# A change to a kernel

A Trainium2 kernel in raw Bass. Each change is traced through the code before it is run; then its result is given, and at the end why.

## The inputs

From the reference program:

~~~python
kernel_name = 'mk_adj_preln_d1_adj_r2_99bdff'
_drawn_inputs = setup_inputs
def setup_inputs(seed: int=0):
    np.random.seed(seed)
    _w = jnp.asarray
    def _rec_inputs():
        import jax
        import jax.numpy as jnp
        _gk = jax.random.key(seed)
        x = 7.22e-05 + 1 * jax.random.normal(jax.random.fold_in(_gk, 1), (16, 512, 512), jnp.float32)
        _a = jax.random.bernoulli(jax.random.fold_in(_gk, 2), 0.00390625, (16, 512, 512))
        _a = jnp.logical_or(_a, jnp.swapaxes(_a, -1, -2))
        _a = jnp.logical_or(_a, jnp.eye(512, dtype=bool))
        adj = _a.astype(jnp.int32)
        return (x, adj)
    x, adj = _rec_inputs()
    def _L0_gnn_setup():
        import jax, jax.numpy as jnp
        import numpy as np
        import math
        D_MODEL = 512
        N_HEADS = 16
        D_HEAD = D_MODEL // N_HEADS
        B, S = (4, 1024)
        key = jax.random.key(seed)
        ks = jax.random.split(key, 10)
        x = jax.random.normal(ks[0], (B, S, D_MODEL), dtype=jnp.float32)
        mask = jax.random.randint(ks[1], (B, S, S), 0, 2, dtype=jnp.int32)
        eye = jnp.eye(S, dtype=jnp.int32)[None]
        mask = jnp.maximum(mask, eye)
        std = 1.0 / math.sqrt(D_MODEL)
        Wq = jax.random.normal(ks[2], (D_MODEL, D_MODEL), dtype=jnp.float32) * std
        Wk = jax.random.normal(ks[3], (D_MODEL, D_MODEL), dtype=jnp.float32) * std
        Wv = jax.random.normal(ks[4], (D_MODEL, D_MODEL), dtype=jnp.float32) * std
        Wo = jax.random.normal(ks[5], (D_MODEL, D_MODEL), dtype=jnp.float32) * std
        bq = jnp.zeros((D_MODEL,), dtype=jnp.float32)
        bk = jnp.zeros((D_MODEL,), dtype=jnp.float32)
        bv = jnp.zeros((D_MODEL,), dtype=jnp.float32)
        bo = jnp.zeros((D_MODEL,), dtype=jnp.float32)
        return {'x': x, 'mask': mask, 'Wq': Wq, 'bq': bq, 'Wk': Wk, 'bk': bk, 'Wv': Wv, 'bv': bv, 'Wo': Wo, 'bo': bo}
    _L0_gnn_all = _L0_gnn_setup()
    _L0_gnn_in = {k: v for k, v in _L0_gnn_all.items() if k in ('Wq', 'bq', 'Wk', 'bk', 'Wv', 'bv', 'Wo', 'bo')}
    del _L0_gnn_all
    return {'x': x, 'adj': adj, 'L0_gnn_Wq': _L0_gnn_in['Wq'], 'L0_gnn_bq': _L0_gnn_in['bq'], 'L0_gnn_Wk': _L0_gnn_in['Wk'], 'L0_gnn_bk': _L0_gnn_in['bk'], 'L0_gnn_Wv': _L0_gnn_in['Wv'], 'L0_gnn_bv': _L0_gnn_in['bv'], 'L0_gnn_Wo': _L0_gnn_in['Wo'], 'L0_gnn_bo': _L0_gnn_in['bo']}
def setup_inputs(seed=0):
    import zlib
    import numpy as np
    out = dict(_drawn_inputs(seed))
    spreads = {'L0_gnn_bq': (0.0, 0.645),
     'L0_gnn_bk': (0.0, 0.8),
     'L0_gnn_bv': (0.0, 0.1),
     'L0_gnn_bo': (0.0, 0.1)}
    factors = {}
    for name, (base, spread) in spreads.items():
        noise = np.random.default_rng([zlib.crc32(name.encode()), seed]).standard_normal(out[name].shape)
        drawn = base * np.exp(spread * noise) if base else spread * noise
        out[name] = jnp.asarray(drawn.astype(out[name].dtype))
    for name, factor in factors.items():
        out[name] = (out[name] * factor).astype(out[name].dtype)
    return out
~~~

## The kernel

This version passes the check below. Parts that the changes do not touch are left out, as marked.

~~~python
from contextlib import ExitStack
import concourse.bass as bass
from concourse import mybir
ALU = mybir.AluOpType
ACT = mybir.ActivationFunctionType
F32 = mybir.dt.float32
F32R = mybir.dt.float32r
BF16 = mybir.dt.bfloat16
I32 = mybir.dt.int32
P = 128
HEADS = 16
GROUP = 4
NT = 4
# ... lines 14 to 21 stand in the diff
LN_EPS = 1e-5
STACK = 96
P_RING = 8
PRODUCTS_AT = {0: range(0, 4), 1: range(4, 8), 3: range(8, 12)}
ON_GPSIMD, LAST_ON_GPSIMD = (4, 5, 6, 12, 13, 14, 15), (4, 12)
TILES = ([("o", t) for t in range(4)]
         + [("q", 0), ("k", 0), ("v", 0), ("q", 1), ("k", 1), ("v", 1), ("q", 2), ("k", 2),
            ("v", 2), ("v", 3), ("q", 3), ("k", 3)])
QKV_TILES = [x for x in TILES if x[0] != "o"]
QK_ORDER = [x for x in TILES if x[0] in "qk"]
TURNS = {1: [("h", 0, 0)], 3: [("m", 1, -1)], 5: [("h", 1, 0)], 8: [("c", 1, -1)], 10: [("h", 2, 0)], 13: [("h", 3, 0)],
         24: [("c", 2, -1)], 40: [("c", 3, -1)], 53: [("m", 0, 0)], 56: [("c", 0, 0)]}
RING = []
for _u in range(SLOTS):
    _c = [x for x in TURNS.get(_u, ()) if x[0] == "c"]
    RING += _c + [("s", _u)] + [x for x in TURNS.get(_u, ()) if x not in _c]
# ... lines 38 to 42 left out
def attention_block(nc, x, adj, Wq, bq, Wk, bk, Wv, bv, Wo, bo, out):
    B, S, D = x.shape
    DH = D // HEADS
    SCALE = float(DH) ** -0.5
    assert S == NT * P and D == NT * P and DH * GROUP == P
# ... lines 48 to 50 left out
    with ExitStack() as ctx:
        def sb(name, shape, dt):
            return ctx.enter_context(nc.sbuf_tensor(name, shape, dt))
        def sem(name):
            return ctx.enter_context(nc.semaphore(name))
        w_hi = {n: sb(f"w{n}_hi", [P, NT, D], F32R) for n in "qkvo"}
        w_lo = {n: sb(f"w{n}_lo", [P, NT, D], F32R) for n in "qkvo"}
# ... lines 58 to 61 left out
        v_sb = sb("v_sb", [P, 6, D], F32)
        oT_hi = sb("oT_hi", [P, NT, S], F32R)
        oT_lo = sb("oT_lo", [P, NT, S], F32R)
        x_tile = sb("x_tile", [P, NT, D], F32)
# ... lines 66 to 70 left out
        part_hi = sb("part_hi", [P, 2, S], F32R)
        part_lo = sb("part_lo", [P, 2, S], F32R)
        y_tile = sb("y_tile", [P, 2, D], F32)
# ... lines 74 to 76 left out
        bo_row = sb("bo_row", [P, D], F32)
# ... lines 78 to 89 left out
        psP = ctx.enter_context(nc.psum_tensor("psP", [P, 2, S], F32))
        psO = ctx.enter_context(nc.psum_tensor("psO", [P, S], F32))
        w_in = {n: [sem(f"w{n}_in{h}") for h in range(2)] for n in "qkvo"}
        cols_in, cols_turned, cols_done = sem("cols_in"), sem("cols_turned"), sem("cols_done")
        bo_in, ones_done = sem("bo_in"), sem("ones_done")
        w_hi_done = {n: sem(f"w{n}_hi_done") for n in "qkvo"}
        w_lo_done = {n: [sem(f"w{n}_lo_done{h}") for h in range(2)] for n in "qkvo"}
        ones_set = sem("ones_set")
        last_y_in = [sem("last_y_in2"), sem("last_y_in3")]
        ident_done = sem("ident_done")
        x_in = [sem(f"x_in{t}") for t in range(NT)]
        adj_in, first_adj_in = sem("adj_in"), [sem(f"first_adj_in{t}") for t in range(NT)]
        y_in = [sem("y_in0"), sem("y_in1")]
        y_out = [sem("y_out0"), sem("y_out1")]
        stack_in = {"q": sem("q_stack_in"), "k": sem("k_stack_in")}
        c_in = sem("c_in")
        stats_done, aggr_done = sem("stats_done"), sem("aggr_done")
        var_done, rstd_done, norm_done = sem("var_done"), sem("rstd_done"), sem("norm_done")
        h_turned, h_hi_done, h_lo_done = sem("h_turned"), sem("h_hi_done"), sem("h_lo_done")
        bias_done = sem("bias_done")
        m_turned, bias_k_done, m_done = sem("m_turned"), sem("bias_k_done"), sem("m_done")
        qkv_done, out_done = sem("qkv_done"), sem("out_done")
        qk_hi_done, qk_lo_done = sem("qk_hi_done"), sem("qk_lo_done")
        v_done = sem("v_done")
        scores1, masked_max, exp1_done = sem("scores1"), sem("masked_max"), sem("exp1_done")
        ln_done, c_sum_done, c_hi_done, c_lo_done = sem("ln_done"), sem("c_sum_done"), sem("c_hi_done"), sem("c_lo_done")
        c_turned, c_rows_done = sem("c_turned"), sem("c_rows_done")
        scores2, exp2_done = sem("scores2"), sem("exp2_done")
        vector_masked, gpsimd_masked = sem("vector_masked"), sem("gpsimd_masked")
        pv_done, o_hi_done, o_lo_done = sem("pv_done"), sem("o_hi_done"), sem("o_lo_done")
        y_plus_bo, y_done = sem("y_plus_bo"), sem("y_done")
        w_staged = {"q": probs[:, 0:4, :], "k": probs[:, 4:8, :], "v": v_sb[:, 2:6, :], "o": probs[:, 0:4, :]}
        LAST = B - 1
        last_turn_bank = (B * len(RING) + RING.index(("c", 3, -1))) % 3
        last_out = [psP[:, 0, :], psP[:, 1, :]] + [ps1[:, i, :] for i in range(3) if i != last_turn_bank]
        def x_view(b, t):
            return x_tile[:, t, :]
        def x_landed(b, t):
            return x_in[t], 16 * (b + 1)
        def adj_view(b, t):
            if b == 0 and t > 0:
                return keep_k[:, t - 1, :] if t < 3 else y_tile[:, 0, :].bitcast(I32)
            return adj_tile[:]
        def adj_landed(b, t):
# ... lines 134 to 140 stand in the diff
        def qkv_before(b, kind, n):
            return 12 * b + QKV_TILES.index((kind, n))
        def have(b):
            return 0 <= b < B
        def due(count):
            return max(count, 0)
        def pass1(k, u):
            return (k, u - S1_AT) if u >= S1_AT else (k - 1, u + SLOTS - S1_AT)
        def bank1(k, item):
            if k == 0 and item[0] == "h":
                return ps1[:, item[1] % 3, :]
            return ps1[:, (k * len(RING) + RING.index(item)) % 3, :]
# ... lines 153 to 163 left out
        def load_stack(queue, b, i, pieces=("hi0", "lo", "hi1")):
            if not have(b):
                return
            kind, g = QK_ORDER[i]
            stack = q_stack if kind == "q" else k_stack
            lo_row = 64 if kind == "q" else 32
            hi_rows = [r for r in (0, 32, 64) if r != lo_row]
            queue.wait_ge(scores2, due(64 * (b - 1) + 16 * (g + 1)))
# ... lines 172 to 184 stand in the diff
            for k in range(first, B + 2):
                step(k, k % 2)
        block = ctx.enter_context(nc.Block())
        @block.sync
        def _(sp):
            def load_x(b, t):
                if have(b):
                    row = 4 * b + t
                    sp.wait_ge(h_turned, due(4 * (b - 1) + t + 1))
                    sp.dma_start(x_view(b, t), x_rows[bass.ds(row, 1)].rearrange("a p d -> (a p) d")
                                 ).then_inc(x_landed(b, t)[0], 16)
            def load_adj(b, t):
                if have(b):
                    row = 4 * b + t
                    if b > 0:
                        sp.wait_ge(bias_done, 4 * b + t)
                    sp.dma_start(adj_view(b, t), adj_rows[bass.ds(row, 1)].rearrange("a p d -> (a p) d")
                                 ).then_inc(adj_landed(b, t)[0], 16)
            def load_y(b, t):
                if have(b):
                    row = 4 * b + t
                    if b == LAST and t >= 2:
                        sp.wait_ge(h_turned, 4 * B)
                    else:
                        sp.wait_ge(y_out[t % 2], due(16 * (2 * b + t // 2)))
                    sp.dma_start(y_view(b, t), x_rows[bass.ds(row, 1)].rearrange("a p d -> (a p) d")
                                 ).then_inc(last_y_in[t - 2] if b == LAST and t >= 2 else y_in[t % 2], 16)
            def store_y(b, t):
                if have(b):
                    row = 4 * b + t
                    sp.wait_ge(y_done, due(4 * b + t + 1))
                    sp.dma_start(out_rows[bass.ds(row, 1)].rearrange("a p d -> (a p) d"), y_view(b, t)
                                 ).then_inc(y_out[t % 2], 16)
            def load_weight(n, w):
                if n == "o":
                    sp.wait_ge(w_lo_done["q"][0], 1)
                    sp.wait_ge(w_lo_done["q"][1], 1)
                for h in range(2):
                    sp.dma_start(w_staged[n][:, 2 * h:2 * h + 2, :], w.rearrange("(t p) d -> p t d", p=P)[:, 2 * h:2 * h + 2, :]
                                 ).then_inc(w_in[n][h], 16)
            def load_ones(g):
                sp.wait_ge(ones_set, 1)
                sp.dma_start(k_stack[STACK:STACK + 2, g].bitcast(F32), oT_hi[0:2].bitcast(F32)).then_inc(ones_done, 16)
# ... lines 228 to 233 stand in the diff
                    if u in (44, 46): load_y(k - 1, (u - 44) // 2)
# ... lines 235 to 242 stand in the diff
                load_x(0, t)
            load_weight("q", Wq)
            load_weight("k", Wk)
            for g in range(NT):
                load_ones(g)
            load_weight("v", Wv)
            for t in range(NT):
# ... lines 250 to 257 stand in the diff
        @block.gpsimd
        def _(pool):
            nc.gpsimd.memset(ident[:], 0.0).then_inc(ident_done, 1)
            nc.gpsimd.memset(minus_half, -0.5).then_inc(ident_done, 1)
            pool.wait_ge(ident_done, 2)
            nc.gpsimd.affine_select(out=ident[:], in_=ident[:], compare_op=ALU.not_equal, fill=1.0, base=0,
                                    pattern=[[-1, P]], channel_multiplier=1).then_inc(ident_done, 1)
            def form_rstd(b, t):
                if have(b):
                    pool.wait_ge(aggr_done, due(4 * b + t + 1))
                    nc.gpsimd.tensor_scalar(mean_var[:, t % 2, 1:2], mean_var[:, t % 2, 1:2], LN_EPS, None, ALU.add
# ... lines 269 to 272 left out
            def add_bo(b, t):
                if have(b):
# ... lines 275 to 280 left out
                    nc.gpsimd.tensor_tensor(y_view(b, t), y_view(b, t), bo_row[:], ALU.add
                                            ).then_inc(y_plus_bo, 1)
            def split_lo(n):
                for h in range(2):
                    pool.wait_ge(w_hi_done[n], h + 1)
                    part = slice(2 * h, 2 * h + 2)
                    nc.gpsimd.tensor_tensor(w_lo[n][:, part, :], w_staged[n][:, part, :], w_hi[n][:, part, :].bitcast(F32), ALU.subtract
                                            ).then_inc(w_lo_done[n][h], 1)
            def mask(b, n):
                kt = n % 16 // 4
                if n < 16 and n % 4 == 0:
                    pool.wait_ge(m_done, due(2 * b + kt // 2 + 1))
                pool.wait_ge(exp2_done, due(64 * b + n + 1))
                bits = probs[:, n % P_RING, :].bitcast(I32)
                nc.gpsimd.tensor_tensor(bits, bits, keep_k[:, kt // 2, :], ALU.mult).then_inc(gpsimd_masked, 1)
# ... lines 296 to 302 stand in the diff
                    b, n = pass2(k, u)
                    if have(b) and on_gpsimd(b, n):
                        mask(b, n)
                    if u == 8 and k - 2 != LAST: add_bo(k - 2, 2)
                    if u == 12 and k - 2 != LAST: add_bo(k - 2, 3)
                    if u == 46: add_bo(k - 1, 0)
                    if u == 54: add_bo(k - 1, 1)
                    if u in (54, 55) and k - 1 == LAST: add_bo(LAST, u - 52)
            pool.wait_ge(ident_done, 3)
            nc.gpsimd.memset(oT_hi[0:2].bitcast(F32), 1.0).then_inc(ones_set, 1)
            pool.wait_ge(ones_set, 1)
            for t in range(NT):
                form_rstd(0, t)
            pool.wait_ge(rstd_done, 4)
            blocks(step, first=0)
        @block.scalar
# ... lines 319 to 326 stand in the diff
                    for part in range(2):
                        act.dma_start(q_stack[STACK + part:STACK + part + 1, g, :, :].rearrange("a j (t q) -> a (j t) q", q=P).bitcast(F32),
                                      c_rows[16 * part:16 * part + 16, :].bitcast(F32)).then_inc(c_in, 16)
            nc.scalar.preload_act_table_set("natural_log_exp_and_others")
            for i, vector in enumerate((bq, bk, bv)):
                act.dma_start(c_rows[NT * i:NT * i + NT, :].bitcast(F32), vector.rearrange("(t p) -> t p", p=P)).then_inc(cols_in, 16)
            def split_weight(n, h):
                act.wait_ge(w_in[n][h], 16)
                part = slice(2 * h, 2 * h + 2)
                nc.scalar.activation(w_hi[n][:, part, :], w_staged[n][:, part, :], ACT.Identity).then_inc(w_hi_done[n], 1)
# ... lines 337 to 350 stand in the diff
                                act.wait_ge(w_lo_done[n][1], 1)
                    b, n = pass1(k, u - 1) if u else pass1(k - 1, SLOTS - 1)
                    if have(b):
                        g, qt, j = n // 16, n % 16 // 4, n % 4
                        col = 4 * j + qt
                        act.wait_ge(masked_max, due(64 * b + n + 1))
                        if n % 16 == 0:
                            act.wait_ge(ln_done, due(4 * b + g))
                        item = bank1(k if u else k - 1, ("s", (u - 1) % SLOTS))
                        nc.scalar.activation(item, item, ACT.Exp, scale=-1.0,
                                             bias=neg_max[:, g % 2, col:col + 1],
                                             accum_out=exp_sum[:, col:col + 1]).then_inc(exp1_done, 1)
                        if n % 16 == 15:
                            act.wait_ge(exp1_done, due(64 * b + n + 1))
                            act.wait_ge(c_lo_done, due(4 * b + g))
                            nc.scalar.activation(c_all[:], exp_sum[:], ACT.Ln).then_inc(ln_done, 1)
                    if u in O_HI_AT and have(k - 1):
                        g = O_HI_AT[u]
# ... lines 369 to 376 stand in the diff
                    if u % 4 == 0:
                        T = (u // 4 - 1) % 16
                        kind, n, b = tile_at(k if u else k - 1, T) or (None, None, None)
# ... lines 380 to 390 stand in the diff
                            nc.scalar.activation(v_sb[:, (4 * b + n) % 6, :], psP[:, T % 2, :], ACT.Identity).then_inc(v_done, 1)
                    b, n = pass2(k, u)
                    if have(b):
                        if n % 4 == 0:
                            act.wait_ge(pv_done, due(16 * b + n // 4 - 1))
# ... lines 396 to 405 stand in the diff
                                act.wait_ge(qkv_done, due(12 * k))
                            nc.scalar.activation(hT_hi[:, :, P * n:P * n + P], bank1(k, (kind, n, rel)).rearrange("p (t q) -> p t q", q=P),
                                                 ACT.Relu).then_inc(h_hi_done, 1)
                        if kind == "m" and have(k + rel):
                            b = k + rel
                            act.wait_ge(m_turned, due(2 * b + n + 1))
                            turned = bank1(k, (kind, n, rel)).bitcast(BF16)
                            act.wait_ge(vector_masked, due(vector_before(64 * (b - 1) + 48 + 8 * n + 8)))
                            nc.scalar.activation(bias_k[:, n, :], turned[:, 0:S], ACT.Identity).then_inc(bias_k_done, 1)
                            act.wait_ge(gpsimd_masked, due(gpsimd_before(64 * (b - 1) + 48 + 8 * n + 8)))
                            nc.scalar.activation(keep_k[:, n, :], turned[:, S:2 * S], ACT.Identity,
                                                 scale=-1.0 / MASKED, bias=1.0).then_inc(m_done, 1)
            blocks(step, first=0)
        @block.vector
# ... lines 420 to 427 stand in the diff
                    dve.wait_ge(aggr_done, due(4 * b + t))
                    nc.vector.bn_stats(stats[:], x_view(b, t)).then_inc(stats_done, 1)
                    dve.wait_ge(norm_done, due(4 * b + t - 1))
                    dve.wait_ge(stats_done, due(4 * b + t + 1))
                    nc.vector.bn_aggr(mean_var[:, t % 2, :], stats[:]).then_inc(aggr_done, 1)
            def normalise(b, t):
                if have(b):
                    dve.wait_ge(rstd_done, due(4 * b + t + 1))
                    nc.vector.tensor_scalar(x_view(b, t), x_view(b, t), mean_var[:, t % 2, 0:1],
                                            rstd[:, t % 2, :], ALU.subtract, ALU.mult).then_inc(norm_done, 1)
            def form_bias(b, t):
                if have(b):
# ... lines 440 to 444 left out
            def form_c(b, g):
                dve.wait_ge(ln_done, due(4 * b + g + 1))
                nc.vector.tensor_tensor(c_all[:], neg_max[:, g % 2, :], c_all[:], ALU.subtract).then_inc(c_sum_done, 1)
# ... lines 448 to 451 left out
                nc.vector.scalar_tensor_tensor(out=c_parts[:, 1, :], in0=c_all[:], scalar=1.0 / SCALE,
                                               in1=c_parts[:, 0, :].bitcast(F32), op0=ALU.mult, op1=ALU.subtract
                                               ).then_inc(c_lo_done, 1)
            def take_turn(k, kind, n, rel):
                b = k + rel
                if not have(b):
                    return
                if kind == "h":
                    dve.wait_ge(h_hi_done, due(4 * b + n + 1))
                    nc.vector.scalar_tensor_tensor(
                        out=hT_lo[:, :, P * n:P * n + P], in0=bank1(k, (kind, n, rel)).rearrange("p (t q) -> p t q", q=P), scalar=0.0,
                        in1=hT_hi[:, :, P * n:P * n + P].bitcast(F32), op0=ALU.max, op1=ALU.subtract
                    ).then_inc(h_lo_done, 1)
                elif kind == "c":
                    dve.wait_ge(c_turned, due(4 * b + n + 1))
                    dve.wait_ge(c_in, due(32 * (4 * b + n)))
                    nc.vector.tensor_copy(c_rows[:], bank1(k, (kind, n, rel))[0:32, 0:P]).then_inc(c_rows_done, 1)
            def split_lo(n, h):
                dve.wait_ge(w_hi_done[n], h + 1)
                part = slice(2 * h, 2 * h + 2)
                nc.vector.tensor_tensor(w_lo[n][:, part, :], w_staged[n][:, part, :], w_hi[n][:, part, :].bitcast(F32), ALU.subtract
                                        ).then_inc(w_lo_done[n][h], 1)
            def step(k, parity):
# ... lines 475 to 485 stand in the diff
                    if have(b):
                        g, qt, j = n // 16, n % 16 // 4, n % 4
                        col = 4 * j + qt
                        if g == 0 and j == 0:
                            dve.wait_ge(bias_done, due(4 * b + qt + 1))
                        dve.wait_ge(scores1, due(64 * b + n + 1))
                        nc.vector.tensor_tensor_reduce(bank1(k, ("s", u)), bank1(k, ("s", u)), bias_q[:, qt, :], -SCALE, 3.0e38,
                                                       ALU.add, ALU.min, neg_max[:, g % 2, col:col + 1]
                                                       ).then_inc(masked_max, 1)
                    b, n = pass2(k, u - 1) if u else pass2(k - 1, SLOTS - 1)
                    if have(b) and not on_gpsimd(b, n):
                        kt = n % 16 // 4
                        if n < 16 and kt % 2 == 0:
                            dve.wait_ge(bias_k_done, due(2 * b + kt // 2 + 1))
                        elif n < 16:
                            dve.wait_ge(m_done, due(2 * b + kt // 2 + 1))
                        dve.wait_ge(exp2_done, due(64 * b + n + 1))
                        tile = probs[:, n % P_RING, :]
                        if kt % 2 == 0:
                            nc.vector.scalar_tensor_tensor(out=tile, in0=bias_k[:, kt // 2, :], scalar=-MASKED, in1=tile,
                                                           op0=ALU.add, op1=ALU.min).then_inc(vector_masked, 1)
                        else:
                            nc.vector.scalar_tensor_tensor(out=tile, in0=keep_k[:, kt // 2, :], scalar=-MASKED, in1=tile,
                                                           op0=ALU.mult, op1=ALU.min).then_inc(vector_masked, 1)
                    if u in C_AT:
# ... lines 511 to 521 stand in the diff
                                                           in1=oT_hi[:, g, half].bitcast(F32), op0=ALU.add, op1=ALU.subtract
                                                           ).then_inc(o_lo_done, 1)
                    if u % 4 == 1 and u != 17 or u == 18:
                        T = (u // 4 - 1) % 16
                        done = tile_at(k if u >= 4 else k - 1, T)
                        if k - 2 == LAST and T < NT:
                            done = ("o", T, LAST)
                        kind, n, b = done or (None, None, None)
                        if kind == "o":
                            dve.wait_ge(out_done, due(4 * b + n + 1))
                            dve.wait_ge(y_plus_bo, due(4 * b + n + 1))
                            nc.vector.tensor_tensor(y_view(b, n), last_out[n] if b == LAST else psP[:, T % 2, :], y_view(b, n), ALU.add
                                                    ).then_inc(y_done, 1)
                        elif kind == "v" and (b == 0 or n >= 2):
                            dve.wait_ge(qkv_done, due(qkv_before(b, kind, n) + 1))
                            dve.wait_ge(pv_done, due(16 * (b - 1) + 12 + n - 1))
                            nc.vector.tensor_copy(v_sb[:, (4 * b + n) % 6, :], psP[:, T % 2, :]).then_inc(v_done, 1)
                        elif kind in ("q", "k"):
# ... lines 540 to 548 stand in the diff
                    at = STATS_AT if k else FIRST_STATS_AT
                    if u in at: ln_stats(k + 1, at.index(u))
                    at = NORM_AT if k else FIRST_NORM_AT
                    if u in at: normalise(k + 1, at.index(u))
            ln_stats(0, 0)
            ln_stats(0, 1)
            normalise(0, 0)
            ln_stats(0, 2)
            normalise(0, 1)
# ... lines 558 to 561 left out
        def _(pe):
            def wait_tile_out(k, T):
                while tile_at(k, T) is None:
                    k, T = (k, T - 2) if T >= 2 else (k - 1, T + 14)
                    if k < 0:
                        return
                kind, n, b = tile_at(k, T)
# ... lines 569 to 572 left out
                else:
                    i = QK_ORDER.index((kind, n))
                    pe.wait_ge(qk_hi_done, due(8 * b + i + 1))
                    pe.wait_ge(qk_lo_done, due(8 * b + i + 1))
            def wait_bank1(k, item):
# ... lines 578 to 582 left out
                at = k * len(RING) + RING.index(item) - 3
                while at >= 0:
                    kb, i = divmod(at, len(RING))
                    at -= 3
                    if RING[i][0] == "s":
                        b, n = pass1(kb, RING[i][1])
                        if have(b):
# ... lines 590 to 592 left out
                    kind, n, rel = RING[i]
                    b = kb + rel
                    if not have(b):
# ... lines 596 to 604 left out
            def three_products(acc, w_h, w_l, m_h, m_l, kt):
                nc.tensor.matmul(acc, w_h, m_h, start=(kt == 0), stop=False)
                nc.tensor.matmul(acc, w_h, m_l, start=False, stop=False)
                return nc.tensor.matmul(acc, w_l, m_h, start=False, stop=(kt == NT - 1))
            def project(k, u):
                T = u // 4
                if tile_at(k, T) is None or u % 4 not in PRODUCTS_AT:
                    return
                for i in PRODUCTS_AT[u % 4]:
                    product(k, T, i // 3, i % 3)
            def product(k, T, kt, i):
# ... lines 616 to 625 stand in the diff
                    pe.wait_ge(o_lo_done, due(4 * b + kt + 1))
                acc = psP[:, T % 2, :]
                rows = slice(P * n, P * n + P)
                if kind in "qk":
                    w_h, w_l, m_h, m_l = w_hi[kind][:, kt, rows], w_lo[kind][:, kt, rows], hT_hi[:, kt, :], hT_lo[:, kt, :]
                elif kind == "v":
                    w_h, w_l, m_h, m_l = hT_hi[:, kt, rows], hT_lo[:, kt, rows], w_hi["v"][:, kt, :], w_lo["v"][:, kt, :]
                else:
                    w_h, w_l, m_h, m_l = oT_hi[:, kt, rows], oT_lo[:, kt, rows], w_hi["o"][:, kt, :], w_lo["o"][:, kt, :]
                last = nc.tensor.matmul(acc, w_l if i == 2 else w_h, m_l if i == 1 else m_h,
                                        start=(kt == 0 and i == 0), stop=(kt == NT - 1 and i == 2))
                if kt == NT - 1 and i == 2:
                    last.then_inc(out_done if kind == "o" else qkv_done, 1)
            def turn(k, kind, n, rel):
                b = k + rel
                if not have(b):
                    return
                bank = bank1(k, (kind, n, rel))
                wait_bank1(k, (kind, n, rel))
# ... lines 645 to 660 left out
            def project_last(g, n):
# ... lines 662 to 667 left out
                    pe.wait_ge(exp1_done, 64 * B)
                rows = slice(P * n, P * n + P)
                last = three_products(last_out[n], oT_hi[:, g, rows], oT_lo[:, g, rows], w_hi["o"][:, g, :], w_lo["o"][:, g, :], g)
                if g == NT - 1:
                    last.then_inc(out_done, 1)
            def step(k, parity):
                for u in range(SLOTS):
                    if k == B and u in LAST_OUT_AT:
# ... lines 676 to 686 stand in the diff
                    if have(b):
                        g, qt, j = n // 16, n % 16 // 4, n % 4
                        if n % 16 == 0:
                            pe.wait_ge(stack_in["q"], due(192 * (4 * b + g + 1)))
                            pe.wait_ge(stack_in["k"], due(192 * (4 * b + g + 1)))
                        wait_bank1(k, ("s", u))
                        nc.tensor.matmul(bank1(k, ("s", u)), q_stack[0:STACK, g, j, P * qt:P * qt + P],
                                         k_stack[0:STACK, g, j, :], start=True, stop=True).then_inc(scores1, 1)
                    b, n = pass2(k, u)
                    if have(b):
                        g, kt, j = n // 16, n % 16 // 4, n % 4
                        if n % 16 == 0:
                            pe.wait_ge(c_in, due(32 * (4 * b + g + 1)))
                        if b == 0 and n == 0:
                            pe.wait_ge(ones_done, 16 * NT)
                            pe.wait_ge(cols_done, 1)
                        pe.wait_ge(exp2_done, due(64 * b + n - 1))
                        nc.tensor.matmul(ps2[:, n % 2, :], k_stack[:, g, j, P * kt:P * kt + P], q_stack[:, g, j, :],
                                         start=True, stop=True).then_inc(scores2, 1)
                    project(k, u)
                    if u % 4 == 2 and have(k - 1):
                        b, n = k - 1, u // 4
                        g, kt = n // 4, n % 4
                        if kt == 0:
                            pe.wait_ge(o_hi_done, due(4 * b + g))
                            pe.wait_ge(o_lo_done, due(4 * b + g))
                        if g == 0:
                            pe.wait_ge(v_done, due(4 * b + kt + 1))
                        pe.wait_ge(exp2_done, due(64 * b + 4 * n + 4))
                        pe.wait_ge(vector_masked, due(vector_before(64 * b + 4 * n + 4)))
                        pe.wait_ge(gpsimd_masked, due(gpsimd_before(64 * b + 4 * n + 4)))
                        for j in range(GROUP):
                            at = DH * (GROUP * g + j)
# ... lines 720 to 726 stand in the diff
            blocks(step, first=0)
_INS = ['x', 'adj', 'L0_gnn_Wq', 'L0_gnn_bq', 'L0_gnn_Wk', 'L0_gnn_bk', 'L0_gnn_Wv', 'L0_gnn_bv', 'L0_gnn_Wo', 'L0_gnn_bo']
def kernel(**inputs):
    import numpy as _np
    import concourse.bacc as _bacc
    from concourse import mybir as _mybir
    from concourse.bass_utils import run_bass_kernel_spmd as _run
    nc = _bacc.Bacc("TRN2", target_bir_lowering=False, num_devices=1, dynamic_dma_scratch_size=256)
# ... lines 735 to 743 left out
~~~

## The check

Each version is built for the chip and then run in the instruction-level simulator with its race detector on. The run must end, and the outputs must be finite and agree with the reference within bounds. A version can fail by a data race, a semaphore race, a deadlock, NaN or inf, wrong values, a read of memory that it has not written, or a refusal by the build. The simulator fills memory that was never written with NaN and refuses most reads of bytes that still belong to an earlier tile.

## Change 1, to the kernel above

~~~diff
--- before.py
+++ after.py
@@ -14,8 +14,8 @@
 SLOTS = 64
 S1_AT, S2_AT = 35, 60
 ADJ_AT = (17, 24, 30, 36)
-FIRST_BIAS_AT = (26, 29, 31, 33)
-FIRST_STATS_AT, FIRST_NORM_AT = (20, 22, 25, 28), (22, 25, 28, 30)
+FIRST_BIAS_AT = (26, 27, 28, 30)
+FIRST_STATS_AT, FIRST_NORM_AT = (18, 20, 22, 24), (20, 22, 24, 26)
 BIAS_AT = (24, 30, 36, 46)
 STATS_AT, RSTD_AT, NORM_AT = (26, 35, 46, 55), (28, 37, 47, 56), (30, 43, 50, 60)
 MASKED = -2.0 ** 100
@@ -134,7 +134,20 @@
             return (adj_in, 16 * (4 * b + t - 3)) if b else (first_adj_in[t], 16)
         def y_view(b, t):
             return x_tile[:, t, :] if b == LAST and t >= 2 else y_tile[:, t % 2, :]
+        def turns(k, u):
+            if k == 0:
+                return [x for x in TURNS.get(u, ()) if x[0] != "h"] + ([("h", u // 2, 0)] if u in (1, 3, 5, 7) else [])
+            return TURNS.get(u, ())
+        def part_of(b, i):
+            return (oT_hi[:, i % 4, :], oT_lo[:, i % 4, :]) if b == 0 else (part_hi[:, i % 2, :], part_lo[:, i % 2, :])
+        def part_user_before(b, i):
+            if b < 2:
+                ring = 2 * (2 - b)
+                return (b, i - ring) if i >= ring else None
+            return (b, i - 2) if i >= 2 else (b - 1, i + 6)
         def tile_at(k, T):
+            if k == 0:
+                return QKV_TILES[T - 3] + (0,) if 3 <= T < 15 else None
             kind, n = TILES[T]
             b = k - 2 if kind == "o" else k
             return (kind, n, b) if have(b) and (kind != "o" or b != LAST) else None
@@ -172,13 +185,13 @@
             for piece in pieces:
                 if piece == "lo":
                     queue.wait_ge(qk_lo_done, due(8 * b + i + 1))
-                    row, part = lo_row, part_lo
+                    row, part = lo_row, part_of(b, i)[1]
                 else:
                     queue.wait_ge(qk_hi_done, due(8 * b + i + 1))
-                    row, part = hi_rows[int(piece[2])], part_hi
+                    row, part = hi_rows[int(piece[2])], part_of(b, i)[0]
                 for j in range(GROUP):
                     queue.dma_start(stack[row:row + 32, g, j, :].bitcast(F32),
-                                    part[32 * j:32 * j + 32, i % 2, :].bitcast(F32)).then_inc(stack_in[kind], 16)
+                                    part[32 * j:32 * j + 32, :].bitcast(F32)).then_inc(stack_in[kind], 16)
         def halves(b, g):
             return [slice(0, S // 2), slice(S // 2, S)] if (b, g) == (LAST, NT - 1) else [slice(0, S)]
         def blocks(step, first):
@@ -228,6 +241,9 @@
             def step(k, parity):
                 for u in range(SLOTS):
                     if u in (12, 14, 16, 18) and k > 0: load_x(k + 1, (u - 12) // 2)
+                    if k == 0 and u == 34: load_weight("o", Wo)
+                    if k == 0 and u == 47:
+                        sp.dma_start(bo_row[:], bo.rearrange("(a d) -> a d", a=1).to_broadcast([P, D])).then_inc(bo_in, 16)
                     if u in ADJ_AT and k: load_adj(k, ADJ_AT.index(u))
                     if u < 20 and u % 4 == 1 and u >= 5: store_y(k - 2, (u - 5) // 4)
                     if u in (7, 11) and k - 2 != LAST: load_y(k - 2, (u + 1) // 4)
@@ -235,8 +251,8 @@
                     if u in (48, 50) and k - 1 == LAST: load_y(LAST, (u - 44) // 2)
                     if u % 4 == 1:
                         done = tile_at(k, u // 4 - 1) if u >= 4 else tile_at(k - 1, 15)
-                        if done == ("k", 0, 0):
-                            load_stack(sp, 0, QK_ORDER.index(("k", 0)), ("lo",))
+                        if done in (("k", 0, 0), ("q", 1, 0)):
+                            load_stack(sp, 0, QK_ORDER.index(done[:2]), ("lo",))
                         elif done and done[0] in "qk":
                             load_stack(sp, done[2], QK_ORDER.index(done[:2]))
             for t in range(NT):
@@ -250,8 +266,6 @@
                 load_x(1, t)
             for t in range(NT):
                 load_adj(0, t)
-            load_weight("o", Wo)
-            sp.dma_start(bo_row[:], bo.rearrange("(a d) -> a d", a=1).to_broadcast([P, D])).then_inc(bo_in, 16)
             blocks(step, first=0)
             for s in y_out:
                 sp.wait_ge(s, 16 * 2 * B)
@@ -296,7 +310,7 @@
             def step(k, parity):
                 for u in range(SLOTS):
                     if k == 0 and u == 8: split_lo("q")
-                    if k == 0 and u == 46: split_lo("o")
+                    if k == 0 and u == 49: split_lo("o")
                     at = RSTD_AT if k else FIRST_STATS_AT
                     if u in at: form_rstd(k + 1, at.index(u))
                     if k == 1 and u == 46: pool.wait_ge(bo_in, 16)
@@ -319,8 +333,7 @@
         def _(act):
             def wait_stack_loaded(k, i):
                 kind, n = QK_ORDER[i]
-                if have(k):
-                    act.wait_ge(stack_in[kind], due(192 * (4 * k + n + 1)))
+                act.wait_ge(stack_in[kind], 192 * (4 * k + n + 1))
             def load_c(b, g):
                 if have(b):
                     act.wait_ge(c_rows_done, due(4 * b + g + 1))
@@ -337,14 +350,14 @@
             def step(k, parity):
                 for u in range(SLOTS):
                     if k == 0:
-                        if u in (3, 12): split_weight("q", u // 12)
-                        if u in (14, 15): split_weight("k", u - 14)
-                        if u in (16, 17): split_weight("v", u - 16)
-                        if u == 18:
+                        if u in (4, 8): split_weight("q", u // 8)
+                        if u in (9, 10): split_weight("k", u - 9)
+                        if u == 11:
                             act.wait_ge(cols_turned, 1)
                             nc.scalar.activation(cols[:, 0:3 * NT], ps2[:, 0, 0:3 * NT], ACT.Identity).then_inc(cols_done, 1)
                             act.wait_ge(cols_done, 1)
-                        if u in (42, 44): split_weight("o", (u - 42) // 2)
+                        if u in (12, 17): split_weight("v", u // 17)
+                        if u in (48, 50): split_weight("o", (u - 48) // 2)
                         if u == 59:
                             for n in "ko":
                                 act.wait_ge(w_lo_done[n][0], 1)
@@ -369,8 +382,8 @@
                         act.wait_ge(pv_done, due(16 * (k - 1) + 4 * g + 4))
                         if g == 0:
                             act.wait_ge(out_done, due(4 * (k - 1)))
-                        if k == 1 and g == 0:
-                            act.wait_ge(ones_done, 16 * NT)
+                        if k == 1:
+                            wait_stack_loaded(0, 4 + g)
                         for i, half in enumerate(halves(k - 1, g)):
                             act.wait_ge(o_lo_done, due(4 * (k - 1) + g + i))
                             nc.scalar.activation(oT_hi[:, g, half], psO[:, half], ACT.Identity, bias=bv_col[:, g:g + 1]).then_inc(o_hi_done, 1)
@@ -380,11 +393,14 @@
                         if kind in ("q", "k"):
                             i = QK_ORDER.index((kind, n))
                             act.wait_ge(qkv_done, due(qkv_before(b, kind, n) + 1))
-                            wait_stack_loaded(*((b, i - 2) if i >= 2 else (b - 1, i + 6)))
+                            if part_user_before(b, i):
+                                wait_stack_loaded(*part_user_before(b, i))
                             bias = (bq_col if kind == "q" else bk_col)[:, n:n + 1]
-                            nc.scalar.activation(part_hi[:, i % 2, :], psP[:, T % 2, :], ACT.Identity, bias=bias).then_inc(qk_hi_done, 1)
-                            if (kind, n, b) == ("k", 0, 0):
-                                load_stack(act, 0, QK_ORDER.index(("k", 0)), ("hi0", "hi1"))
+                            if (kind, n, b) == ("q", 0, 0):
+                                act.wait_ge(ones_done, 16 * NT)
+                            nc.scalar.activation(part_of(b, i)[0], psP[:, T % 2, :], ACT.Identity, bias=bias).then_inc(qk_hi_done, 1)
+                            if (kind, n, b) in (("k", 0, 0), ("q", 1, 0)):
+                                load_stack(act, 0, QK_ORDER.index((kind, n)), ("hi0", "hi1"))
                         elif kind == "v" and b > 0 and n < 2:
                             act.wait_ge(qkv_done, due(qkv_before(b, kind, n) + 1))
                             act.wait_ge(pv_done, due(16 * (b - 1)))
@@ -396,10 +412,10 @@
                         act.wait_ge(scores2, due(64 * b + n + 1))
                         nc.scalar.activation(probs[:, n % P_RING, :], ps2[:, n % 2, :], ACT.Exp, scale=SCALE
                                              ).then_inc(exp2_done, 1)
-                    for kind, n, rel in TURNS.get(u - 1, ()):
+                    for kind, n, rel in turns(k, u - 1):
                         if kind == "c":
                             load_c(k + rel, n)
-                    for kind, n, rel in TURNS.get(u, ()):
+                    for kind, n, rel in turns(k, u):
                         if kind == "h" and have(k):
                             act.wait_ge(h_turned, due(4 * k + n + 1))
                             if n == 0:
@@ -420,8 +436,7 @@
         def _(dve):
             def wait_stack_loaded(k, i):
                 kind, n = QK_ORDER[i]
-                if have(k):
-                    dve.wait_ge(stack_in[kind], due(192 * (4 * k + n + 1)))
+                dve.wait_ge(stack_in[kind], 192 * (4 * k + n + 1))
             def ln_stats(b, t):
                 if have(b):
                     dve.wait_ge(*x_landed(b, t))
@@ -475,11 +490,11 @@
                 for u in range(SLOTS):
                     if k == 0:
                         if u == 3: normalise(0, 3)
-                        if u in (16, 17): split_lo("k", u - 16)
-                        if u in (18, 19): split_lo("v", u - 18)
-                        if u == 20:
+                        if u in (9, 10): split_lo("k", u - 9)
+                        if u in (14, 18): split_lo("v", u // 18)
+                        if u == 14:
                             dve.wait_ge(cols_done, 1)
-                    for kind, n, rel in TURNS.get(u, ()):
+                    for kind, n, rel in turns(k, u):
                         if kind == "c":
                             take_turn(k, kind, n, rel)
                     b, n = pass1(k, u)
@@ -511,11 +526,13 @@
                         g, rel = C_AT[u]
                         if have(k + rel):
                             form_c(k + rel, g)
-                    for kind, n, rel in TURNS.get(u - 1, ()):
+                    for kind, n, rel in turns(k, u - 1):
                         if kind != "c":
                             take_turn(k, kind, n, rel)
                     if u in O_LO_AT and have(k - 1):
                         g = O_LO_AT[u]
+                        if k == 1:
+                            wait_stack_loaded(0, 4 + g)
                         for i, half in enumerate(halves(k - 1, g)):
                             dve.wait_ge(o_hi_done, due(4 * (k - 1) + g + 1 + i))
                             nc.vector.scalar_tensor_tensor(out=oT_lo[:, g, half], in0=psO[:, half], scalar=bv_col[:, g:g + 1],
@@ -540,9 +557,10 @@
                             i = QK_ORDER.index((kind, n))
                             dve.wait_ge(qk_hi_done, due(8 * b + i + 1))
                             bias = (bq_col if kind == "q" else bk_col)[:, n:n + 1]
-                            wait_stack_loaded(*((b, i - 2) if i >= 2 else (b - 1, i + 6)))
-                            nc.vector.scalar_tensor_tensor(out=part_lo[:, i % 2, :], in0=psP[:, T % 2, :], scalar=bias,
-                                                           in1=part_hi[:, i % 2, :].bitcast(F32), op0=ALU.add, op1=ALU.subtract
+                            if part_user_before(b, i):
+                                wait_stack_loaded(*part_user_before(b, i))
+                            nc.vector.scalar_tensor_tensor(out=part_of(b, i)[1], in0=psP[:, T % 2, :], scalar=bias,
+                                                           in1=part_of(b, i)[0].bitcast(F32), op0=ALU.add, op1=ALU.subtract
                                                            ).then_inc(qk_lo_done, 1)
                     at = BIAS_AT if k else FIRST_BIAS_AT
                     if u in at: form_bias(k, at.index(u))
@@ -616,10 +634,12 @@
                 kind, n, b = tile_at(k, T)
                 if kt == 0 and i == 0:
                     wait_tile_out(*((k, T - 2) if T >= 2 else (k - 1, T + 14)))
-                    if T == 4:
+                    if (kind, n) == ("q", 0):
                         pe.wait_ge(h_hi_done, due(4 * b + 4))
                         pe.wait_ge(h_lo_done, due(4 * b + 4))
                 if i == 0 and b == 0 and n == 0 and kt % 2 == 0:
+                    pe.wait_ge(w_hi_done[kind], kt // 2 + 1)
+                if i == 2 and b == 0 and n == 0 and kt % 2 == 0:
                     pe.wait_ge(w_lo_done[kind][kt // 2], 1)
                 if i == 0 and T == 0 and kind == "o":
                     pe.wait_ge(o_hi_done, due(4 * b + kt + 1))
@@ -676,11 +696,11 @@
                         project_last(*LAST_OUT_AT[u])
                     if k == B + 1 and u < NT:
                         project_last(NT - 1, u)
-                    if k == 0 and u == 14:
+                    if k == 0 and u == 8:
                         pe.wait_ge(cols_in, 48)
                         nc.tensor.transpose(ps2[:, 0, 0:3 * NT], c_rows[0:3 * NT, :].bitcast(F32), ident[0:3 * NT, 0:3 * NT]
                                             ).then_inc(cols_turned, 1)
-                    for kind, n, rel in TURNS.get(u, ()):
+                    for kind, n, rel in turns(k, u):
                         if kind == "c":
                             turn(k, kind, n, rel)
                     b, n = pass1(k, u)
@@ -720,7 +740,7 @@
                             last = nc.tensor.matmul(psO[32 * j:32 * j + 32, :], v_sb[:, (4 * b + kt) % 6, at:at + DH],
                                                     probs[:, (4 * n + j) % P_RING, :], start=(kt == 0), stop=(kt == NT - 1))
                         last.then_inc(pv_done, 1)
-                    for kind, n, rel in TURNS.get(u, ()):
+                    for kind, n, rel in turns(k, u):
                         if kind != "c":
                             turn(k, kind, n, rel)
             pe.wait_ge(ident_done, 3)
~~~

### Trace

1. The hunks in order.
 - Constants: `FIRST_BIAS_AT`, `FIRST_STATS_AT` and `FIRST_NORM_AT` move earlier.
 - `turns`: the block-0 `h` turns move to u = 1, 3, 5, 7. `part_of` puts block-0 parts in `oT_hi`/`oT_lo`, four slots. `part_user_before` gives the slot's earlier user. `tile_at` runs block 0 at T = 3..14.
 - `load_stack` reads `part_of`; it increments `q_stack_in`/`k_stack_in`.
 - SP: `load_weight("o")` goes to u = 34 and `bo_row` to u = 47; for `q1` SP loads only `lo`.
 - Pool: `split_lo("o")` goes to u = 49.
 - ACT: `wait_stack_loaded` loses its guard; weight splits move; a `ones_done` wait moves to `q0`; stack waits are added before `oT_hi` at k = 1; `q1` hi pieces are loaded by ACT.
 - DVE: `split_lo` for k and v move; the `cols_done` wait goes to u = 14; stack waits are added before `oT_lo` at k = 1.
 - PE: `h` waits are keyed on `("q", 0)`; weight waits split into `w_hi_done` at i = 0 and `w_lo_done` at i = 2; the `cols` transpose goes to u = 8.

2. `tile_at(0, T)`. `QKV_TILES` is q0,k0,v0,q1,k1,v1,q2,k2,v2,v3,q3,k3, so q0 is T=3, v0 T=5, q1 T=6, k1 T=7, q2 T=9, k3 T=14, and T=15 is None. At k = 1, u = 0 ACT uses `or (None, None, None)`; DVE has the same fallback. For q0, `wait_tile_out(0,1)` falls to (0,-1), then (-1,15), and returns. At k = 1, T = 5 it walks (1,3), (1,1), (0,15), (0,13), which is q3, the last user of bank 1. The psP banks close.

3. Does DVE drain T=3? The condition skips u = 17 and takes u = 18, where (18//4 - 1) = 3, so q0's low half is formed there. PE reuses bank 1 at u = 20 after `qk_lo_done` 1. That works.

4. `h` turns use banks 0, 1, 2, 0. PE issues h0 at u = 1, ACT takes it at u = 1, DVE at u = 2; h3 at u = 7 needs bank 0 after h0. `normalise(0, 3)` is at DVE u = 3, ahead of h3. The lines of `wait_bank1` for this case are left out. The q0 wait for `h_hi_done` 4 and `h_lo_done` 4 comes at u = 12 on PE, before scores at u = 35, so later ps1 users are covered.

5. Weight waits. For q and k the product i = 1 reads `w_hi` only, so a `w_lo` wait at i = 2 suffices. For v the operands are `m_l = w_lo["v"]`, and `m_l if i == 1`: product i = 1 of v0 reads `w_lo["v"]` before the new wait. Is it written? PE at T = 5 has already waited for `qk_lo_done` 1, from DVE at u = 18. Both `split_lo("v")` instructions (u = 14 and the top of u = 18) precede that on DVE. The Trainium skill's TensorE page calls ACT and DVE queues strict FIFO, so the increment follows both splits. The wait is misplaced, but this order covers it. For "o", PE passes `exp2_done` waits that come from ACT after its u = 59 waits on `w_lo_done["o"]`.

6. Weight staging. q: ACT u = 4, 8, Pool u = 8. k: ACT 9, 10, DVE 9, 10. v: ACT 12, 17, DVE 14, 18. Each consumer follows its producer in slot order, so no cycle appears. "o" overwrites `probs[:, 0:4]` after both `w_lo_done["q"]` waits; exps reach probs from u = 60, after the waits at 59. `bo_in` is waited on at k = 1, u = 46, after the load at u = 47 of k = 0.

7. `cols`: PE transposes at u = 8, ACT copies at u = 11, and DVE waits at u = 14 before its first q bias at u = 18. ps2 bank 0 is reused only after `cols_done`. Block-1 statistics: `ln_stats(1, 2)` at u = 22 needs `norm_done` 5, given by `normalise(1, 0)` at u = 20. Both hold.

8. `oT_hi[0:2]` holds the ones that `load_ones` reads. ACT's first write there is q0's part, behind `ones_done` 64. That closes. Part slots: q0,k0,q1,k1 take slots 0..3 and q2..k3 reuse them. At k = 1, `oT` slot g waits for part 4+g, the right last user, provided that the semaphore value means what it says.

9. Does it? One stack load is 3 pieces x 4 DMAs x 16 = 192. Before the change the ring had two slots, so ACT waited for q0's 192 before forming q1, and q1's loads could start only once q0's had landed. Now `part_user_before(0, 2)` has ring = 2 * 2 = 4, and `i >= ring` is false, so None. ACT and DVE form q1 with no wait on `q_stack_in`.

10. Is there another wait that separates the two? q0: SP issues 12 DMAs at u = 17 after `qk_hi_done` 1 and `qk_lo_done` 1. q1: ACT issues 8 at u = 28 and SP 4 at u = 29, after `qk_hi_done` 3 and `qk_lo_done` 3. The `scores2` wait in `load_stack` is `due(-64 + 16*(g+1))`, which is 0. The q1 projection needs psP drained, which counts `qk_*_done` or `v_done`, not the stack loads. PE's first wait on the stack is at u = 35. Nothing orders q0's completion before the start of q1's DMAs.

11. Consequence: `q_stack_in` can rise to 384 from two unordered groups. PE at u = 35 waits `due(192 * (4 * b + g + 1))` = 192 for b = 0, g = 0. Eight of q0's DMAs and four of q1's meet it too, and the matmul would then read `q_stack[0:STACK, 0]` with rows not landed. The DMA page of the Trainium skill warns of exactly this: two DMAs in flight on one semaphore can fill each other's count, with no completion order across queues, and here SP and ACT both issue.

12. Same on the k side: k0 (ACT hi, SP lo) and k1 (SP, T = 7, u = 33) share `k_stack_in` with `part_user_before(0, 3)` None, and PE waits for 192. At i = 4, u = 40, ACT waits 192 before overwriting `oT_hi[:, 0, :]`, the source of q0's loads; that wait is just as ambiguous. From block 1 on, the ring of two restores the separation.

13. Could twelve slots of distance save it? Time makes q0's landing likely, but that is not an order; the race detector judges order. Elsewhere the kernel gives each in-flight load its own semaphore (`x_in`, `first_adj_in`, `w_in`) or waits for the full total (`ones_done`, `cols_in`), so nothing else printed shares this pattern.

14. Weighing: the v0 `w_lo` read is ordered through DVE's queue; the block-0 schedule and reused buffers close. The mixed counts of `q_stack_in` and `k_stack_in` remain, met first at PE's 192 wait for block 0, group 0. The data race on the stack and part slots follows from the same cause, after the ambiguous wait. The forecast is a semaphore race.

Verdict before the run: it fails with a semaphore race (chance of passing: 14 in 100).

### Result

The version failed with a semaphore race.

~~~text
SemaphoreRace: PE (I-15663) waits for semaphore $142 q_stack_in >= 192, which can be met by SP (I-88) (incremented it to 16), SP (I-89) (incremented it to 32), SP (I-90) (incremented it to 48), SP (I-91) (incremented it to 64), SP (I-93) (incremented it to 80), SP (I-94) (incremented it to 96), SP (I-95) (incremented it to 112), SP (I-96) (incremented it to 128), SP (I-98) (incremented it to 144), SP (I-99) (incremented it to 160), SP (I-100) (incremented it to 176), SP (I-101) (incremented it to 192) and also by SP (I-90) (incremented it to 48), SP (I-91) (incremented it to 64), SP (I-93) (incremented it to 80), SP (I-94) (incremented it to 96), SP (I-95) (incremented it to 112), SP (I-96) (incremented it to 128), SP (I-98) (incremented it to 144), SP (I-99) (incremented it to 160), SP (I-100) (incremented it to 176), SP (I-101) (incremented it to 192), Activation (I-3976) (incremented 
~~~

## Trying a fix

Steps 9 to 12 found it: PE (I-15663) waits for `q_stack_in >= 192`; q0's SP (I-88) to SP (I-101) meet it, but so does a set including q1's Activation (I-3976), where the message is cut. Each stack load, `k_stack_in`'s too, must wait for its predecessor's full count.

~~~diff
--- before.py
+++ after.py
@@ -183,4 +183,5 @@
             hi_rows = [r for r in (0, 32, 64) if r != lo_row]
             queue.wait_ge(scores2, due(64 * (b - 1) + 16 * (g + 1)))
+            queue.wait_ge(stack_in[kind], 192 * (4 * b + g))
             for piece in pieces:
                 if piece == "lo":
~~~

Both issuing queues now start a group's DMAs only after all earlier increments of that semaphore, so each 192-multiple has one meaning, across the block boundary too. The four part slots stay. No wait cycle appears: q0's SP loads need nothing from ACT after u = 20, and k0's two queues both wait for zero. The remaining risk is a hidden fault, chiefly the v0 read of `w_lo`, which rests on DVE's queue order. Chance of passing: 85 in 100.

The patched version passed the check.

The run confirms that waiting for the previous group's full count cures the reported race on `q_stack_in`; the patched version was not run on a chip. It gives up the overlap of a group's loads with those of the group before it on the same semaphore, and ACT's queue now also waits at u = 28 until `q0`'s loads have landed. "must wait for its predecessor's full count" is too strong: a semaphore per group would also do. The v0 `w_lo` wait could move to i = 1, untested.

## Why change 1 failed

The deciding rule is in the DMA page: DMAs in flight on one semaphore can fill each other's count. The old kernel's `wait_stack_loaded(b, i - 2)` made each group land before the next began. On a chip the count could be reached with some of `q0`'s rows not landed, and the matmul could then read what those rows held before; the page reports such stale reads on trn2. This kernel on a chip is not run.

The trace in hindsight. The forecast was right, and steps 9 to 11 decided it. One false detail: in step 2 the walk for `q0` goes from (0, 1) straight to (-1, 15), since `T - 2` is taken only for T >= 2; the conclusion stands.

Step 12 credits the ring of two from block 1 on, but `part_user_before(1, 0)` is None. What orders block 1's `q0` loads is PE's wait for 768 at k = 1, u = 19, ahead of the last `q0` product.

Step 13's list is incomplete: it leaves out `y_in`, `adj_in` and `c_in`, each shared by successive loads. For `c_in` DVE waits for the earlier count before it rewrites `c_rows`; in `load_y` the `y_out` wait orders the reuse of a slot; `load_adj` waits for `bias_done`, and the code of `form_bias` is left out. Step 4 rested on left-out `wait_bank1` lines.

The result confirms the q side of step 11; step 12's k-side fault is not in the message. The patched version orders k by the same line. The other doubts are left to its passing run.

To carry over. When a change gives parts more buffer slots and so drops the wait between successive DMA groups, check whether those groups still share one counting semaphore whose lower threshold a consumer waits for. If they do, the later group's increments must be ordered after that wait or after the increments that it counts.
